# A change to a kernel

A Trainium2 kernel in raw Bass. Each change is traced through the code before it is run; then its result is given, and at the end why.

## The inputs

From the reference program:

~~~python
kernel_name = 'mk_macaron_d1_jaxref_r8_4f4652'
~~~

The reference program's inputs, by name, type and shape:

~~~text
L0_attn_x: float32 [4, 256, 256]
L0_attn_Wr: float32 [256, 256]
L0_attn_Wk: float32 [256, 256]
L0_attn_Wv: float32 [256, 256]
L0_attn_Wg: float32 [256, 256]
L0_attn_Wo: float32 [256, 256]
L0_attn_time_decay: float32 [16, 16]
L0_attn_time_first: float32 [16, 16]
L0_attn_tm_k: float32 [256]
L0_attn_tm_v: float32 [256]
L0_attn_tm_r: float32 [256]
L0_attn_tm_g: float32 [256]
L0_attn_ln_w: float32 [256]
L0_attn_ln_b: float32 [256]
L0_ffn_gate_weight: float32 [16, 256]
L0_ffn_e_score_correction_bias: float32 [16]
L0_ffn_gate_proj: float32 [16, 176, 256]
L0_ffn_up_proj: float32 [16, 176, 256]
L0_ffn_down_proj: float32 [16, 256, 176]
L0_ffn_shared_gate_w: float32 [352, 256]
L0_ffn_shared_up_w: float32 [352, 256]
L0_ffn_shared_down_w: float32 [256, 352]
~~~

## The kernel

This version passes the check below. Parts that the changes do not touch are left out, as marked.

~~~python
from contextlib import ExitStack
import concourse.bass as bass
import numpy as np
from concourse import mybir
F32 = mybir.dt.float32
F32R = mybir.dt.float32r
ALU = mybir.AluOpType
ACT = mybir.ActivationFunctionType
AX_X = mybir.AxisListType.X
P = 128
BATCH, SEQ, C = 4, 256, 256
TOKENS = BATCH * SEQ
HALVES = 2
N = TOKENS // HALVES
HB = BATCH // HALVES
K = C // P
HEADS, D = 16, 16
E, I, GROUPS, TOP_GROUPS, TOP_K, N_SHARED = 16, 176, 4, 2, 6, 2
ROUTE_SCALE = 2.5
EPS = 1e-5
SHARED_TILES = -(-I * N_SHARED // P)
EXPERT_TILES = E * I // P
TILES = SHARED_TILES + EXPERT_TILES
PASSES = 2 * HALVES
STEPS = PASSES * TILES
WCOLS = 2 * K * P + C
TT = N // P
UNITS = K * D
RAW, GR, DR = 3, 3, 5
BR, IR = 2, 3
CR = 3
PR, VR, SR = 3, 4, 3
DOWN_LAG = 2
GU = 2 * K * P
C_HEAD, C_IDENT, C_GATE = 0, P, 2 * P
C_BIAS = C_GATE + K * E
C_RSTE = C_BIAS + E
C_RSTG = C_RSTE + TT * E
C_PAR = C_RSTG + TT * GROUPS
PARAMS = ("time_decay", "time_first", "tm_v", "tm_k", "tm_r", "tm_g", "ln_w", "ln_b")
C_END = C_PAR + K * len(PARAMS)
MIX = ("v", "k", "r", "g")
AT_SPLIT, AT_NORM_B, AT_DECAY = 5, 10, 14
AT_NORM_A, AT_MIX, AT_UNITS, AT_PREP = 2, 3, 6, 7
SLOTS_PER_STEP, SCAN_LAG, READ_LAG, SUM_LAG = 3, 1, 2, 4
SLOTS = UNITS + SUM_LAG
V_AHEAD, CB_AHEAD = 4, 3
AT_OUT = AT_UNITS + -(-SLOTS // SLOTS_PER_STEP)
AT_HALF_OUT = AT_UNITS + (D - 1 + SUM_LAG) // SLOTS_PER_STEP + 1
AT_NORM_O, AT_NORM_F = AT_OUT + 1, AT_OUT + 3
assert AT_NORM_F + 3 < TILES
EARLY, MIDDLE, LATE = range(3)
def norm_places():
    places = {"f1": ((AT_NORM_B, LATE), (AT_NORM_B + 1, MIDDLE))}
    for a in range(HALVES):
        at = TILES * (a + 1)
        places[f"a{a}"] = ((at + AT_NORM_A, EARLY), (at + AT_NORM_A, LATE))
        places[f"o{a}"] = ((at + AT_NORM_O, MIDDLE), (at + AT_NORM_O + 1, EARLY))
        places[f"f{a + 2}"] = ((at + AT_NORM_F, LATE), (at + AT_NORM_F + 1, MIDDLE))
    return places
PLACES = norm_places()
ROUTE_AT = (-1, AT_NORM_B + 2, TILES + AT_NORM_F + 2, 2 * TILES + AT_NORM_F + 2)
def means_at(s, *where):
    return [n for n in PLACES if PLACES[n][0][0] == s and PLACES[n][0][1] in where]
def variances_at(s, *where):
    return [n for n in PLACES if PLACES[n][1][0] == s and PLACES[n][1][1] in where]
def routed_at(s):
    return ROUTE_AT.index(s) if s in ROUTE_AT else None
NORM = {"f0": 0, "f1": 1, "a0": 2, "o0": 3, "f2": 4, "a1": 5, "o1": 6, "f3": 7}
def macaron(nc, x_d, w_d, aw_d, c_d, sums_d, comb_d, out_d):
    ctx = ExitStack()
    with ctx:
        def sb(name, shape, dt=F32):
            return ctx.enter_context(nc.sbuf_tensor(name, shape, dt))
        def pb(name, shape):
            return ctx.enter_context(nc.psum_tensor(name, shape, F32))
        def sem(name):
            return ctx.enter_context(nc.semaphore(name))
        cst = sb("cst", [P, C_END])
        ones_c = sb("ones_c", [P, P])
        sum_j = sb("sum_j", [P, D, P])
        head_ones = cst[:, C_HEAD:C_HEAD + P]
        ident = cst[:, C_IDENT:C_IDENT + P]
        gate_t = cst[:, C_GATE:C_GATE + K * E].rearrange("p (k e) -> p k e", k=K)
        bias = cst[:, C_BIAS:C_BIAS + E]
        def par(name, k):
            at = C_PAR + K * PARAMS.index(name) + k
            return cst[:, at:at + 1]
        eps = sb("eps", [P, 1])
        lam = sb("lam", [P, K])
# ... lines 91 to 98 left out
        w_raw = sb("w_raw", [P, RAW, WCOLS])
        w_hi = sb("w_hi", [P, GR, GU], F32R)
        w_lo = sb("w_lo", [P, GR, GU], F32R)
        d_hi = sb("d_hi", [P, DR, C], F32R)
        d_lo = sb("d_lo", [P, DR, C], F32R)
        h_hi = sb("h_hi", [P, 2, K, N], F32R)
        h_lo = sb("h_lo", [P, 2, K, N], F32R)
        sil = sb("sil", [P, BR, N])
        inter = sb("inter", [P, BR, N])
        in_hi = sb("in_hi", [P, IR, N], F32R)
        in_lo = sb("in_lo", [P, IR, N], F32R)
        cb = sb("cb", [P, CR, N])
        var_t = sb("var_t", [P, N // 32, 32])
        sd = sb("sd", [P, N // 32])
        rsd = sb("rsd", [P, N // 32])
        rstd = sb("rstd", [P, N])
        score = sb("score", [P, TT, E])
        choice = sb("choice", [P, TT, E])
        pair = sb("pair", [P, 2, TT * GROUPS, 2])
        g4 = sb("g4", [P, 8, TT, GROUPS])
        g1 = sb("g1", [P, 8, TT])
        rt = sb("rt", [P, 5, TT, E])
        top8 = sb("top8", [P, TT, 8])
        comb = sb("comb", [P, TT, E])
        comb_t = sb("comb_t", [E, N])
        ha = sb("ha", [P, K, N])
        hf = ha
        xx = sb("xx", [P, K, N])
        xm = sb("xm", [P, 2, K, N])
        xc, sq = xm[:, 0], xm[:, 1]
        xm_hi = sb("xm_hi", [P, 2, K, N], F32R)
        xm_lo = sb("xm_lo", [P, 2, K, N], F32R)
        proj = {m: sb(f"{m}_t", [P, K, N]) for m in MIX}
        vb = sb("vb", [P, VR, N])
        kv = early[:, 0:2 * N].rearrange("p (r t) -> p r t", r=2)
        state = sb("state", [P, SR, N + 1])
        rs = early[:, 2 * N:].rearrange("p (r t) -> p r t", r=PR)
        og, og_hi, og_lo = xm[:, 1], xm_hi[:, 1], xm_lo[:, 1]
        ysb = xm[:, 0]
        Y = pb("Y", [P, K, N])
        G = pb("G", [P, N])
        U = pb("U", [P, N])
        O = pb("O", [P, N])
        A = [pb("A0", [P, N]), pb("A1", [P, N])]
        c_loaded, aw_loaded = sem("c_loaded"), sem("aw_loaded")
        cb_loaded = [sem(f"cb_loaded{i}") for i in range(CR)]
        comb_stored = sem("comb_stored")
        sum_loaded = sem("sum_loaded")
        x_loaded = [sem(f"x_loaded{half}") for half in range(HALVES)]
        w_loaded = [sem(f"w_loaded{i}") for i in range(RAW)]
        ones_set, eps_set, lam_done, decay_done, dt_set, dt_done = (
            sem(n) for n in ("ones_set", "eps_set", "lam_done", "decay_done", "dt_set", "dt_done"))
        state0_set = sem("state0_set")
        aw_hi_done, aw_lo_done = sem("aw_hi_done"), sem("aw_lo_done")
        ln_sum, ln_mean, ln_xc, ln_sq, ln_sqsum, ln_var, ln_turned, ln_sd, ln_rsd, ln_rstd, ln_h = (
            sem(n) for n in ("ln_sum", "ln_mean", "ln_xc", "ln_sq", "ln_sqsum", "ln_var", "ln_turned",
                             "ln_sd", "ln_rsd", "ln_rstd", "ln_h"))
        h_hi_done, h_lo_done = sem("h_hi_done"), sem("h_lo_done")
        w_hi_done, w_lo_done, d_hi_done, d_lo_done = (
            sem(n) for n in ("w_hi_done", "w_lo_done", "d_hi_done", "d_lo_done"))
        g_done, u_done, down_done = sem("g_done"), sem("u_done"), sem("down_done")
        sil_done, up_done, scaled_done = sem("sil_done"), sem("up_done"), sem("scaled_done")
        in_hi_done, in_lo_done, ffn_added = sem("in_hi_done"), sem("in_lo_done"), sem("ffn_added")
        logits_done, tanh_done, route_step, comb_done, comb_tr, comb_t_done = (
            sem(n) for n in ("logits_done", "tanh_done", "route_step", "comb_done", "comb_tr", "comb_t_done"))
        xx_done, xm_done, xm_hi_done, xm_lo_done, proj_mm, proj_out = (
            sem(n) for n in ("xx_done", "xm_done", "xm_hi_done", "xm_lo_done", "proj_mm", "proj_out"))
        gate_sig, ruk_done, r_masked, diag_mm, diag_v = (
            sem(n) for n in ("gate_sig", "ruk_done", "r_masked", "diag_mm", "diag_v"))
        vb_loaded = [sem(f"vb_loaded{i}") for i in range(VR)]
        kv_done, scan_done, rs_done, red_done, o_added, o_gated = (
            sem(n) for n in ("kv_done", "scan_done", "rs_done", "red_done", "o_added", "o_gated"))
        og_hi_done, og_lo_done, wo_mm, y_out, z_step, att_added = (
            sem(n) for n in ("og_hi_done", "og_lo_done", "wo_mm", "y_out", "z_step", "att_added"))
        out_stored = sem("out_stored")
        block = ctx.enter_context(nc.Block())
        def half_x(half):
            return x[:, :, half * N:(half + 1) * N]
        cb_count = {x: ((x % TILES - SHARED_TILES + 1) * P - 1) // I - (x % TILES - SHARED_TILES) * P // I + 1
                    for x in range(STEPS) if x % TILES >= SHARED_TILES}
        def cb_value(s):
            slot = experts_before(s) % CR
            return 16 * sum(c for x, c in cb_count.items() if x <= s and experts_before(x) % CR == slot)
        def over_k(ap):
            return ap.unsqueeze(1).broadcast_to([P, K, N])
        def experts_before(s):
            return s // TILES * EXPERT_TILES + max(0, s % TILES - SHARED_TILES)
        def is_expert(s):
            return s % TILES >= SHARED_TILES
        def slots_of(p, t):
            if p not in (1, 2) or not AT_UNITS <= t < AT_OUT:
                return ()
            first = (t - AT_UNITS) * SLOTS_PER_STEP
            return tuple(n for n in range(first, first + SLOTS_PER_STEP) if n < SLOTS)
        @block.sync
        def _(sp):
            sp.dma_start(half_x(0), x_d[:, :, 0:N]).then_inc(x_loaded[0], 16)
            def load_vb(a, n):
                i = UNITS * a + n
                if n >= UNITS:
                    return
                k, j = divmod(n, D)
                if i >= VR:
                    sp.wait_ge(kv_done, i - VR + 1)
                rows = proj["v"][j::D, k, :]
                sp.dma_start(vb[:, i % VR, :], rows.unsqueeze(1).broadcast_to([P // D, D, N])).then_inc(
                    vb_loaded[i % VR], 16)
            def pieces(s):
                first = (s % TILES - SHARED_TILES) * P
                at = first
                while at < first + P:
                    e = at // I
                    end = min((e + 1) * I, first + P)
                    yield e, at - first, end - first
                    at = end
            def load_cb(s):
                p, t = divmod(s, TILES)
# ... lines 216 to 232 left out
            for s in range(STEPS + V_AHEAD):
                load_cb(s - CB_AHEAD)
                vp, vt = divmod(s - V_AHEAD, TILES)
                if vp in (1, 2) and vt == AT_UNITS:
                    sp.wait_ge(proj_out, K * (len(MIX) * (vp - 1) + 1))
                    for n in range(VR - 1):
                        load_vb(vp - 1, n)
# ... lines 240 to 251 left out
                if s == 3:
                    sp.dma_start(sum_j[:], sums_d).then_inc(sum_loaded, 16)
            for half in range(HALVES):
                for k in range(K):
# ... lines 256 to 259 left out
        def _(pool):
# ... lines 261 to 267 left out
            def split_w(s):
                pool.wait_ge(w_loaded[s % RAW], 16 * (s // RAW + 1))
                pool.wait_ge(w_hi_done, s + 1)
                if s >= GR:
                    pool.wait_ge(u_done, s - GR + 1)
                nc.gpsimd.tensor_tensor(w_lo[:, s % GR, :], w_raw[:, s % RAW, 0:GU],
                                        w_hi[:, s % GR, :].bitcast(F32), ALU.subtract).then_inc(w_lo_done, 1)
            def scale(s):
                n = experts_before(s)
                pool.wait_ge(sil_done, s + 1)
                pool.wait_ge(cb_loaded[n % CR], cb_value(s))
                nc.gpsimd.tensor_tensor(sil[:, s % BR, :], sil[:, s % BR, :], cb[:, n % CR, :],
                                        ALU.mult).then_inc(scaled_done, 1)
            def slot(a, n):
                n -= READ_LAG
                i = UNITS * a + n
                if 0 <= n < UNITS:
                    pool.wait_ge(r_masked, a + 1)
                    pool.wait_ge(scan_done, i + 1)
                    if i >= PR:
                        pool.wait_ge(red_done, i - PR + 1)
                    nc.gpsimd.tensor_tensor(rs[:, i % PR, :], proj["r"][:, n // D, :], state[:, i % SR, 0:N],
                                            ALU.mult).then_inc(rs_done, 1)
            def og_low(a, k):
                pool.wait_ge(og_hi_done, K * a + k + 1)
                nc.gpsimd.tensor_tensor(og_lo[:, k, :], og[:, k, :], og_hi[:, k, :].bitcast(F32),
                                        ALU.subtract).then_inc(og_lo_done, 1)
# ... lines 295 to 313 left out
        def _(act):
            act.dma_start(cst[:], c_d).then_inc(c_loaded, 16)
            def set_decay():
                act.wait_ge(c_loaded, 16)
                nc.scalar.activation(lam[:], cst[:, C_PAR:C_PAR + K], ACT.Exp).then_inc(lam_done, 1)
                act.wait_ge(lam_done, 1)
                nc.scalar.activation(decay[:], lam[:], ACT.Exp, scale=-1.0).then_inc(decay_done, 1)
            def norm_squares(n):
                for k in range(K):
                    act.wait_ge(ln_xc, K * n + k + 1)
                    nc.scalar.activation(sq[:, k, :], xc[:, k, :], ACT.Square).then_inc(ln_sq, 1)
            def norm_root(n):
                act.wait_ge(ln_turned, n + 1)
                if n:
                    act.wait_ge(ln_rsd, n)
                else:
                    act.wait_ge(eps_set, 1)
                nc.scalar.activation(sd[:], var_t[:, :, 0], ACT.Sqrt, bias=eps[:, 0:1]).then_inc(ln_sd, 1)
            def h_high(p):
                act.wait_ge(ln_h, NORM[f"f{p}"] + 1)
                if p >= 2:
                    act.wait_ge(u_done, (p - 1) * TILES)
                nc.scalar.copy(h_hi[:, p % 2], hf[:]).then_inc(h_hi_done, 1)
            def route(p):
                act.wait_ge(logits_done, p + 1)
                if p:
                    act.wait_ge(comb_done, p)
                nc.scalar.activation(score[:], A[0][:, 0:TT * E].rearrange("p (t e) -> p t e", t=TT),
                                     ACT.Tanh, scale=0.5).then_inc(tanh_done, 1)
            def route_out(p):
                act.wait_ge(comb_tr, p + 1)
                if p:
                    act.wait_ge(comb_stored, 16 * p)
                nc.scalar.copy(comb_t[:], A[1][0:E, :]).then_inc(comb_t_done, 1)
            def w_high(s):
                act.wait_ge(w_loaded[s % RAW], 16 * (s // RAW + 1))
                if s >= GR:
                    act.wait_ge(u_done, s - GR + 1)
                nc.scalar.copy(w_hi[:, s % GR, :], w_raw[:, s % RAW, 0:GU]).then_inc(w_hi_done, 1)
            def down_high(s):
                act.wait_ge(w_loaded[s % RAW], 16 * (s // RAW + 1))
                if s >= DR:
                    act.wait_ge(down_done, K * (s - DR + 1))
                nc.scalar.copy(d_hi[:, s % DR, :], w_raw[:, s % RAW, GU:WCOLS]).then_inc(d_hi_done, 1)
            def tile(s):
                act.wait_ge(g_done, s + 1)
                if s >= BR:
                    act.wait_ge(up_done, s - BR + 1)
                nc.scalar.activation(sil[:, s % BR, :], G[:], ACT.Silu).then_inc(sil_done, 1)
            def tile_high(s):
                act.wait_ge(up_done, s + 1)
                if s >= IR:
                    act.wait_ge(down_done, K * (s - IR + 1))
                nc.scalar.copy(in_hi[:, s % IR, :], inter[:, s % BR, :]).then_inc(in_hi_done, 1)
            def mix_high(a, m):
                i = len(MIX) * a + m
                act.wait_ge(xm_done, 2 * (i + 1))
                if i >= 2:
                    act.wait_ge(proj_mm, K * (i - 1))
                if m < 2 and a:
                    act.wait_ge(wo_mm, K * a)
                nc.scalar.copy(xm_hi[:, m % 2], xm[:, m % 2]).then_inc(xm_hi_done, 1)
            def project_out(a, m):
                for k in range(K):
                    i = K * (len(MIX) * a + m) + k
                    act.wait_ge(proj_mm, i + 1)
                    if a:
                        act.wait_ge(o_gated, K)
                    func = ACT.Tanh if MIX[m] == "g" else ACT.Copy
                    nc.scalar.activation(proj[MIX[m]][:, k, :], A[k][:], func,
                                         scale=0.5 if MIX[m] == "g" else 1.0).then_inc(proj_out, 1)
            def og_high(a, k):
                act.wait_ge(o_gated, K * a + k + 1)
                nc.scalar.copy(og_hi[:, k, :], og[:, k, :]).then_inc(og_hi_done, 1)
            def y_copy(a):
                for k in range(K):
                    act.wait_ge(wo_mm, K * a + k + 1)
                    if a:
                        act.wait_ge(ln_xc, K * (NORM["o0"] + 1))
                    nc.scalar.copy(ysb[:, k, :], A[k][:]).then_inc(y_out, 1)
            set_decay()
            norm_squares(0)
# ... lines 396 to 401 left out
            for s in range(STEPS):
# ... lines 403 to 410 left out
                for n in variances_at(s, EARLY, MIDDLE):
                    norm_root(NORM[n])
                if p in (1, 2) and t in (AT_MIX + 2, AT_MIX + 3):
                    project_out(a, 2 * (t - AT_MIX - 2))
                if p in (1, 2) and t == AT_MIX + 2:
                    mix_high(a, 2)
                if (q := routed_at(s)) is not None:
# ... lines 418 to 448 left out
        def _(dve):
            steps = [0]
            def step(ins):
                steps[0] += 1
                ins.then_inc(route_step, 1)
            def so_far():
                dve.wait_ge(route_step, steps[0])
            def norm_source(name):
                kind, i = name[0], int(name[1])
                if kind == "o":
                    dve.wait_ge(y_out, K * (i + 1))
                    return ysb
                if kind == "a":
                    dve.wait_ge(ffn_added, K * (i + 1))
                elif i < 2:
                    dve.wait_ge(x_loaded[i], 16)
                else:
                    dve.wait_ge(att_added, K * (i - 1))
                return half_x(i % HALVES)
            def norm_sum(name):
                n, src = NORM[name], norm_source(name)
                if n:
                    dve.wait_ge(ln_var, n)
                nc.vector.tensor_tensor(sq[:, 0, :], src[:, 0, :], src[:, 1, :], ALU.add).then_inc(ln_sum, 1)
            def norm_center(name):
                n, src = NORM[name], norm_source(name)
                dve.wait_ge(ln_mean, n + 1)
                if n:
                    dve.wait_ge(ln_sq, K * n)
                    dve.wait_ge(ln_h, n)
                for k in range(K):
                    nc.vector.tensor_tensor(xc[:, k, :], src[:, k, :], A[0][:],
                                            ALU.subtract).then_inc(ln_xc, 1)
            def norm_square_sum(name):
                n = NORM[name]
                dve.wait_ge(ln_sq, K * (n + 1))
                nc.vector.tensor_tensor(sq[:, 0, :], sq[:, 0, :], sq[:, 1, :], ALU.add).then_inc(ln_sqsum, 1)
            def norm_turn(name):
                n = NORM[name]
                dve.wait_ge(ln_var, n + 1)
                if n:
                    dve.wait_ge(ln_sd, n)
                nc.vector.transpose(var_t[:].rearrange("p a b -> p (a b)"), A[1][:]).then_inc(ln_turned, 1)
            def norm_scale(name, dst):
# ... lines 493 to 503 left out
                dve.wait_ge(ln_xc, K * (n + 1))
                nc.vector.tensor_tensor(dst, xc, over_k(rstd[:]), ALU.mult).then_inc(ln_h, 1)
            def ffn_scale(p):
                if p:
                    dve.wait_ge(logits_done, p)
                    dve.wait_ge(h_hi_done, p)
                    dve.wait_ge(h_lo_done, p)
                norm_scale(f"f{p}", hf[:])
            def ffn_low(p):
                dve.wait_ge(h_hi_done, p + 1)
                if p >= 2:
                    dve.wait_ge(u_done, (p - 1) * TILES)
                nc.vector.tensor_tensor(h_lo[:, p % 2], hf[:], h_hi[:, p % 2].bitcast(F32),
                                        ALU.subtract).then_inc(h_lo_done, 1)
            def top(values, thr, k, resets, out, t1, t2, cnt):
# ... lines 519 to 525 left out
                step(nc.vector.tensor_tensor_scan(t2.rearrange(flat), resets, t1.rearrange(flat), 0.0,
                                                  ALU.mult, ALU.add))
                so_far()
                step(nc.vector.tensor_tensor(t2, t2, cnt.unsqueeze(2).broadcast_to([P, TT, n]), ALU.add))
                so_far()
                step(nc.vector.scalar_tensor_tensor(out=t1.rearrange(flat), in0=t2.rearrange(flat),
                                                    scalar=float(k), in1=t1.rearrange(flat),
                                                    op0=ALU.is_le, op1=ALU.mult))
                so_far()
                step(nc.vector.tensor_tensor(out, out, t1, ALU.add))
            by_expert = "p t (g i) -> p (t g) i"
            def choose_groups(p):
                dve.wait_ge(tanh_done, p + 1)
                if p:
                    dve.wait_ge(comb_done, p)
                step(nc.vector.tensor_scalar(score[:], score[:], 0.5, 0.5, ALU.mult, ALU.add))
                so_far()
                step(nc.vector.tensor_tensor(choice[:], score[:], bias.unsqueeze(1).broadcast_to([P, TT, E]),
# ... lines 544 to 571 left out
            def choose_experts(p):
# ... lines 573 to 578 left out
                step(nc.vector.tensor_tensor(rt[:, 0].rearrange(by_expert, g=GROUPS),
                                             choice[:].rearrange(by_expert, g=GROUPS), in_group, ALU.mult))
                so_far()
                for tt in range(TT):
                    step(nc.vector.max(out=top8[:, tt, :], in_=rt[:, 0, tt, :]))
                so_far()
            def weigh_experts(p):
                top(rt[:, 0], top8[:, :, TOP_K - 1], TOP_K, cst[:, C_RSTE:C_RSTE + TT * E],
                    rt[:, 1], rt[:, 2], rt[:, 3], g1[:, 5])
                so_far()
                total, scale = g1[:, 5], g1[:, 6]
                step(nc.vector.tensor_tensor(rt[:, 4], rt[:, 1], score[:], ALU.mult))
                so_far()
                step(nc.vector.tensor_reduce(total, rt[:, 4], AX_X, ALU.add))
                so_far()
                step(nc.vector.tensor_scalar(total, total, 1e-20, None, ALU.add))
                so_far()
                step(nc.vector.reciprocal(scale, total))
                so_far()
                step(nc.vector.tensor_tensor(rt[:, 3], rt[:, 4], scale.unsqueeze(2).broadcast_to([P, TT, E]),
                                             ALU.mult))
                so_far()
                if p:
                    dve.wait_ge(comb_tr, p)
                nc.vector.tensor_scalar(comb[:], rt[:, 3], ROUTE_SCALE, None, ALU.mult).then_inc(comb_done, 1)
            def tile(s):
                if is_expert(s):
                    dve.wait_ge(scaled_done, experts_before(s) + 1)
                else:
                    dve.wait_ge(sil_done, s + 1)
                dve.wait_ge(u_done, s + 1)
                if s >= BR:
                    dve.wait_ge(in_lo_done, s - BR + 1)
                nc.vector.tensor_tensor(inter[:, s % BR, :], sil[:, s % BR, :], U[:], ALU.mult).then_inc(up_done, 1)
            def down_low(s):
                dve.wait_ge(d_hi_done, s + 1)
                if s >= DR:
                    dve.wait_ge(down_done, K * (s - DR + 1))
                nc.vector.tensor_tensor(d_lo[:, s % DR, :], w_raw[:, s % RAW, GU:WCOLS],
                                        d_hi[:, s % DR, :].bitcast(F32), ALU.subtract).then_inc(d_lo_done, 1)
            def tile_low(s):
                dve.wait_ge(in_hi_done, s + 1)
                if s >= IR:
                    dve.wait_ge(down_done, K * (s - IR + 1))
                nc.vector.tensor_tensor(in_lo[:, s % IR, :], inter[:, s % BR, :],
                                        in_hi[:, s % IR, :].bitcast(F32), ALU.subtract).then_inc(in_lo_done, 1)
            def add_ffn(p):
                for k in range(K):
                    dve.wait_ge(down_done, K * ((p + 1) * TILES - 1) + k + 1)
                    xk = half_x(p % HALVES)[:, k, :]
                    nc.vector.scalar_tensor_tensor(out=xk, in0=Y[:, k, :], scalar=0.5, in1=xk, op0=ALU.mult,
                                                   op1=ALU.add).then_inc(ffn_added, 1)
            def shift(a):
                h4 = ha[:].rearrange("p k (b t) -> p (k b) t", t=SEQ)
                x4 = xx[:].rearrange("p k (b t) -> p (k b) t", t=SEQ)
                dve.wait_ge(ln_h, NORM[f"a{a}"] + 1)
                nc.vector.tensor_tensor(x4[:, :, 1:SEQ], h4[:, :, 0:SEQ - 1], h4[:, :, 1:SEQ],
                                        ALU.subtract).then_inc(xx_done, 1)
                nc.vector.tensor_tensor(x4[:, :, 0:1], h4[:, :, 1:2], h4[:, :, 0:1],
                                        ALU.subtract).then_inc(xx_done, 1)
            def mix(a, m):
                i = len(MIX) * a + m
                dve.wait_ge(xx_done, 2 * (a + 1))
                if i >= 2:
                    dve.wait_ge(xm_hi_done, i - 1)
                    dve.wait_ge(xm_lo_done, i - 1)
                if m == 1 and a:
                    dve.wait_ge(og_hi_done, K * a)
                    dve.wait_ge(og_lo_done, K * a)
                for k in range(K):
                    nc.vector.scalar_tensor_tensor(
                        out=xm[:, m % 2, k, :], in0=xx[:, k, :], scalar=par(f"tm_{MIX[m]}", k),
                        in1=ha[:, k, :], op0=ALU.mult, op1=ALU.add).then_inc(xm_done, 1)
            def gate(a):
                dve.wait_ge(proj_out, K * len(MIX) * (a + 1))
                nc.vector.tensor_scalar(proj["g"][:], proj["g"][:], 0.5, 0.5, ALU.mult,
                                        ALU.add).then_inc(gate_sig, 1)
            def mix_low(a, m):
                i = len(MIX) * a + m
                dve.wait_ge(xm_hi_done, i + 1)
                if i >= 2:
                    dve.wait_ge(proj_mm, K * (i - 1))
                if m < 2 and a:
                    dve.wait_ge(wo_mm, K * a)
                nc.vector.tensor_tensor(xm_lo[:, m % 2], xm[:, m % 2], xm_hi[:, m % 2].bitcast(F32),
                                        ALU.subtract).then_inc(xm_lo_done, 1)
            def before_units(a):
                dve.wait_ge(proj_out, K * (len(MIX) * a + MIX.index("r") + 1))
                for k in range(K):
                    nc.vector.scalar_tensor_tensor(
                        out=xx[:, k, :], in0=proj["r"][:, k, :], scalar=par("time_first", k),
                        in1=proj["k"][:, k, :], op0=ALU.mult, op1=ALU.mult).then_inc(ruk_done, 1)
                dve.wait_ge(ruk_done, K * (a + 1))
                nc.vector.memset(proj["r"][:].rearrange("p k (b t) -> p (k b) t", t=SEQ)[:, :, 0:1],
                                 0.0).then_inc(r_masked, 1)
            def own_value(a):
                for k in range(K):
                    dve.wait_ge(diag_mm, K * a + k + 1)
                    nc.vector.tensor_tensor(ha[:, k, :], A[k][:], proj["v"][:, k, :],
                                            ALU.mult).then_inc(diag_v, 1)
            def add_diag(a, k):
                i = K * a + k
                dve.wait_ge(red_done, UNITS * a + D * (k + 1))
                dve.wait_ge(diag_v, i + 1)
                nc.vector.tensor_tensor(ysb[:, k, :], O[:], ha[:, k, :], ALU.add).then_inc(o_added, 1)
                dve.wait_ge(o_added, i + 1)
                dve.wait_ge(gate_sig, a + 1)
                nc.vector.tensor_tensor(og[:, k, :], ysb[:, k, :], proj["g"][:, k, :],
                                        ALU.mult).then_inc(o_gated, 1)
            def scan(a, n):
                i = UNITS * a + n
                dve.wait_ge(kv_done, i + 1)
                if i >= SR:
                    dve.wait_ge(rs_done, i - SR + 1)
                nc.vector.tensor_tensor_scan(state[:, i % SR, 1:N + 1], decay_t[:, n // D, :], kv[:, i % 2, :],
                                             0.0, ALU.mult, ALU.add).then_inc(scan_done, 1)
            def outer(a, n):
                i = UNITS * a + n
                if n == 0:
                    dve.wait_ge(proj_out, K * (len(MIX) * a + MIX.index("k") + 1))
                dve.wait_ge(vb_loaded[i % VR], 16 * (i // VR + 1))
                if i >= 2:
                    dve.wait_ge(scan_done, i - 1)
                nc.vector.tensor_tensor(kv[:, i % 2, :], proj["k"][:, n // D, :], vb[:, i % VR, :],
                                        ALU.mult).then_inc(kv_done, 1)
            def slot(a, n):
                if 0 <= n - SCAN_LAG < UNITS:
                    scan(a, n - SCAN_LAG)
                if n < UNITS:
                    outer(a, n)
                if n == D - 1 + SUM_LAG:
                    add_diag(a, 0)
            def out_scale(a):
                norm_scale(f"o{a}", xx[:])
                dve.wait_ge(ln_h, NORM[f"o{a}"] + 1)
                for k in range(K):
                    nc.vector.tensor_scalar(ha[:, k, :], xx[:, k, :], par("ln_w", k), par("ln_b", k),
                                            ALU.mult, ALU.add).then_inc(z_step, 1)
                dve.wait_ge(z_step, K * (a + 1))
                for k in range(K):
                    xk = x[:, k, a * N:(a + 1) * N]
                    nc.vector.tensor_tensor(xk, xk, ha[:, k, :], ALU.add).then_inc(att_added, 1)
            def units_begin():
                dve.wait_ge(dt_done, K)
                dve.wait_ge(state0_set, 1)
                dve.wait_ge(aw_hi_done, 5)
                dve.wait_ge(aw_lo_done, 5)
            def spread_decay():
                dve.wait_ge(decay_done, 1)
                dve.wait_ge(dt_set, 2)
                for k in range(K):
                    nc.vector.tensor_scalar(decay_t[:, k, :], decay_t[:, k, :], decay[:, k:k + 1], None,
                                            ALU.mult).then_inc(dt_done, 1)
            norm_sum("f0")
            norm_center("f0")
# ... lines 734 to 740 left out
            for s in range(STEPS):
                p, t = divmod(s, TILES)
                a, slots = p - 1, slots_of(p, t)
                if p in (1, 2) and t == AT_UNITS:
                    units_begin()
                for n in slots[:2]:
                    slot(a, n)
                if t == DOWN_LAG - 1 and p:
                    add_ffn(p - 1)
                    if p in (1, 2):
# ... lines 751 to 761 left out
                tile(s)
                if p in (1, 2) and t == AT_UNITS:
                    before_units(a)
                for n in slots[2:]:
# ... lines 766 to 777 left out
                if (q := routed_at(s)) is not None:
                    choose_groups(q)
                if (q := routed_at(s - 1)) is not None:
                    weigh_experts(q)
                if p == 0:
                    if t == AT_NORM_B - 1:
                        norm_sum("f1")
                    if 0 <= t - AT_SPLIT < 5:
                        m = t - AT_SPLIT
                        dve.wait_ge(aw_hi_done, m + 1)
                        nc.vector.tensor_tensor(aw_lo[:, m], aw_raw[:, m], aw_hi[:, m].bitcast(F32),
                                                ALU.subtract).then_inc(aw_lo_done, 1)
                    if t == AT_DECAY:
                        spread_decay()
                if p in (1, 2):
                    if t == AT_NORM_A:
                        if a:
                            dve.wait_ge(att_added, K * a)
                        norm_scale(f"a{a}", ha[:])
                        shift(a)
                    if t == AT_MIX:
                        mix(a, 0)
                        mix(a, 1)
                        mix_low(a, 0)
                        mix_low(a, 1)
                    if t == AT_MIX + 1:
                        mix(a, 2)
                        mix(a, 3)
                    if t == AT_MIX + 2:
                        mix_low(a, 2)
                        mix_low(a, 3)
                    if t == AT_PREP:
                        gate(a)
                        own_value(a)
                    if t == AT_OUT - 1:
                        add_diag(a, 1)
                    if t == AT_NORM_O + 1:
                        out_scale(a)
                        norm_sum(f"f{p + 1}")
            add_ffn(PASSES - 1)
        @block.tensor
        def _(pe):
            def three(out, w_h, w_l, m_h, m_l, first, last):
                nc.tensor.matmul(out, w_h, m_h, start=first, stop=False)
                nc.tensor.matmul(out, w_l, m_h, start=False, stop=False)
                return nc.tensor.matmul(out, w_h, m_l, start=False, stop=last)
            def norm_mean(name):
                n = NORM[name]
                pe.wait_ge(ln_sum, n + 1)
                if n:
                    pe.wait_ge(ln_xc, K * n)
                nc.tensor.matmul(A[0][:], ones_c[:], sq[:, 0, :], start=True, stop=True).then_inc(ln_mean, 1)
            def norm_var(name):
                n = NORM[name]
                pe.wait_ge(ln_sqsum, n + 1)
                if n:
                    pe.wait_ge(ln_turned, n)
                nc.tensor.matmul(A[1][:], ones_c[:], sq[:, 0, :], start=True, stop=True).then_inc(ln_var, 1)
            def logits(p):
                pe.wait_ge(ln_h, NORM[f"f{p}"] + 1)
                for tt in range(TT):
                    for k in range(K):
                        mm = nc.tensor.matmul(A[0][:, tt * E:(tt + 1) * E], hf[:, k, tt * P:(tt + 1) * P],
                                              gate_t[:, k, :], start=(k == 0), stop=(k == K - 1))
                mm.then_inc(logits_done, 1)
            def turn_comb(p):
                pe.wait_ge(ln_turned, NORM[f"f{p}"] + 1)
                pe.wait_ge(comb_done, p + 1)
                for tt in range(TT):
                    mm = nc.tensor.transpose(A[1][0:E, tt * P:(tt + 1) * P], comb[:, tt], ident)
                mm.then_inc(comb_tr, 1)
            def gate_up(s, gu):
                p = s // TILES
                bank, done, free = ((G, g_done, sil_done), (U, u_done, up_done))[gu]
                pe.wait_ge(w_lo_done, s + 1)
                if s % TILES == 0:
                    pe.wait_ge(h_hi_done, p + 1)
                    pe.wait_ge(h_lo_done, p + 1)
                if s:
                    pe.wait_ge(free, s)
                for k in range(K):
                    at = (gu * K + k) * P
                    mm = three(bank[:], w_hi[:, s % GR, at:at + P], w_lo[:, s % GR, at:at + P],
                               h_hi[:, p % 2, k, :], h_lo[:, p % 2, k, :], k == 0, k == K - 1)
                mm.then_inc(done, 1)
            def down(s):
                p, t = divmod(s, TILES)
                pe.wait_ge(d_lo_done, s + 1)
                pe.wait_ge(in_hi_done, s + 1)
                pe.wait_ge(in_lo_done, s + 1)
                if t == 0 and p:
                    pe.wait_ge(ffn_added, K * p)
                for c in range(K):
                    cols = slice(c * P, (c + 1) * P)
                    mm = three(Y[:, c, :], d_hi[:, s % DR, cols], d_lo[:, s % DR, cols],
                               in_hi[:, s % IR, :], in_lo[:, s % IR, :], t == 0, t == TILES - 1)
                    mm.then_inc(down_done, 1)
            def project(a, m):
                i = len(MIX) * a + m
                pe.wait_ge(xm_hi_done, i + 1)
                pe.wait_ge(xm_lo_done, i + 1)
                pe.wait_ge(aw_lo_done, m + 1)
                for c in range(K):
                    if m == 0:
                        pe.wait_ge(ln_turned, NORM[f"a{a}"] + 1)
                    else:
                        pe.wait_ge(proj_out, K * (i - 1) + c + 1)
                    for k in range(K):
                        cols = slice(c * P, (c + 1) * P)
                        mm = three(A[c][:], aw_hi[:, m, k, cols], aw_lo[:, m, k, cols],
                                   xm_hi[:, m % 2, k, :], xm_lo[:, m % 2, k, :], k == 0, k == K - 1)
                    mm.then_inc(proj_mm, 1)
            def diag(a):
                pe.wait_ge(ruk_done, K * (a + 1))
                for k in range(K):
                    pe.wait_ge(proj_out, K * len(MIX) * (a + 1))
                    nc.tensor.matmul(A[k][:], head_ones, xx[:, k, :], start=True, stop=True).then_inc(diag_mm, 1)
            def slot(a, n):
                n -= SUM_LAG
                if not 0 <= n < UNITS:
                    return
                i = UNITS * a + n
                k, j = divmod(n, D)
                pe.wait_ge(rs_done, i + 1)
                if j == 0 and K * a + k:
                    pe.wait_ge(o_added, K * a + k)
                nc.tensor.matmul(O[:], sum_j[:, j, :], rs[:, i % PR, :], start=(j == 0),
                                 stop=(j == D - 1)).then_inc(red_done, 1)
            def out_project(a):
                pe.wait_ge(diag_v, K * (a + 1))
                for k in range(K):
                    pe.wait_ge(og_hi_done, K * a + k + 1)
                    pe.wait_ge(og_lo_done, K * a + k + 1)
                    for c in range(K):
                        cols = slice(c * P, (c + 1) * P)
                        mm = three(A[c][:], aw_hi[:, 4, k, cols], aw_lo[:, 4, k, cols],
                                   og_hi[:, k, :], og_lo[:, k, :], k == 0, k == K - 1)
                        if k == K - 1:
                            mm.then_inc(wo_mm, 1)
            def others(s, where):
                p, t = divmod(s, TILES)
                a = p - 1
                for n in means_at(s, where):
                    if n[0] != "o":
                        pe.wait_ge(tanh_done, p + 1)
                    norm_mean(n)
                for n in variances_at(s, where):
                    if n[0] != "o":
                        pe.wait_ge(comb_t_done, p + 1)
                    norm_var(n)
                if where == MIDDLE and (q := routed_at(s)) is not None:
                    logits(q)
                if where == LATE and (q := routed_at(s - 2)) is not None:
                    turn_comb(q)
                if where != EARLY and p in (1, 2) and t in (AT_MIX + 2, AT_MIX + 3):
                    project(a, 2 * (t - AT_MIX - 2) + (where == LATE))
                if where == LATE and p in (1, 2):
                    if t == AT_PREP:
                        pe.wait_ge(sum_loaded, 16)
                        diag(a)
                    if t == AT_OUT:
                        out_project(a)
            pe.wait_ge(ones_set, 1)
            norm_mean("f0")
            norm_var("f0")
            pe.wait_ge(c_loaded, 16)
            logits(0)
            for s in range(STEPS + DOWN_LAG):
                p, t = divmod(s, TILES)
                a, slots = p - 1, slots_of(p, t)
                if s < STEPS:
                    gate_up(s, 0)
                    others(s, EARLY)
                for n in slots[:1]:
                    slot(a, n)
                if s >= DOWN_LAG:
                    down(s - DOWN_LAG)
                if s >= STEPS:
                    continue
                others(s, MIDDLE)
                for n in slots[1:2]:
                    slot(a, n)
                gate_up(s, 1)
                for n in slots[2:]:
                    slot(a, n)
                others(s, LATE)
def constants():
    c = np.zeros((P, C_END), np.float32)
    head = np.arange(P) // D
    c[:, C_HEAD:C_HEAD + P] = head[:, None] == head[None, :]
    c[:, C_IDENT:C_IDENT + P] = np.eye(P)
    sums = np.zeros((P, D, P), np.float32)
    for j in range(D):
        sums[:, j, :] = (head[:, None] == head[None, :]) & (np.arange(P) % D == j)[None, :]
    c[:, C_RSTE:C_RSTE + TT * E] = np.arange(TT * E) % E != 0
    c[:, C_RSTG:C_RSTG + TT * GROUPS] = np.arange(TT * GROUPS) % GROUPS != 0
    return c, sums
def kernel(**inputs):
# ... lines 976 to 980 left out
    def rows(shared, routed):
        return np.concatenate([shared, pad, routed.reshape(E * I, C)])
# ... lines 983 to 985 left out
    w = np.concatenate([gate.reshape(TILES, P, K * P), up.reshape(TILES, P, K * P), down], axis=2)
    aw = np.stack([a[f"attn_W{m}"].T.reshape(K, P, C).transpose(1, 0, 2) for m in (*MIX, "o")], axis=1)
    c, sums = constants()
    c[:, C_GATE:C_GATE + K * E] = a["ffn_gate_weight"].T.reshape(K, P, E).transpose(1, 0, 2).reshape(P, K * E)
# ... lines 990 to 994 left out
    for name, v in (("x", x), ("w", w), ("aw", aw), ("consts", c), ("sums", sums)):
        v = np.ascontiguousarray(v)
        arrays[f"in_{name}_dram"] = v
        args.append(nc.dram_tensor(f"in_{name}_dram", v.shape, mybir.dt.from_np(v.dtype), kind="ExternalInput").ap())
    args.append(nc.dram_tensor("comb_dram", (E, N), F32, kind="Internal").ap())
    args.append(nc.dram_tensor("out_0_dram", (P, K, TOKENS), F32, kind="ExternalOutput").ap())
# ... lines 1001 to 1005 left out
~~~

## The check

Each version is built for the chip and then run in the instruction-level simulator with its race detector on. The run must end, and the outputs must be finite and agree with the reference within bounds. A version can fail by a data race, a semaphore race, a deadlock, NaN or inf, wrong values, a read of memory that it has not written, or a refusal by the build. The simulator fills memory that was never written with NaN and refuses most reads of bytes that still belong to an earlier tile. The race detector takes semaphore waits and drains, with what follows from them, as order. Queue order serves between TensorE's matmuls and transposes, except in the row-tile case below; on another engine it does not order a compute instruction's write after an earlier compute instruction's read, whatever the distance. It also counts as data races, when nothing orders them, two engines on one PSUM bank and 32-partition quadrant, reads included; two matmuls from different row tiles of one tiling mode into one bank and quadrant; and two Pool instructions in which different Q7 cores both read or both write the same 16 partitions, the cores being counted from each operand's start partition. A wait on an engine's compute instruction covers its earlier compute instructions. Most reads of SBUF or PSUM bytes last written under another tensor's name are refused, padding included.

## Change 1, to the kernel above

~~~diff
--- before.py
+++ after.py
@@ -136,10 +136,10 @@
         og, og_hi, og_lo = xm[:, 1], xm_hi[:, 1], xm_lo[:, 1]
         ysb = xm[:, 0]
         Y = pb("Y", [P, K, N])
-        G = pb("G", [P, N])
-        U = pb("U", [P, N])
-        O = pb("O", [P, N])
+        G = [pb("G0", [P, N]), pb("G1", [P, N])]
+        U = [pb("U0", [P, N]), pb("U1", [P, N])]
         A = [pb("A0", [P, N]), pb("A1", [P, N])]
+        O = A[1]
         c_loaded, aw_loaded = sem("c_loaded"), sem("aw_loaded")
         cb_loaded = [sem(f"cb_loaded{i}") for i in range(CR)]
         comb_stored = sem("comb_stored")
@@ -359,7 +359,7 @@
                 act.wait_ge(g_done, s + 1)
                 if s >= BR:
                     act.wait_ge(up_done, s - BR + 1)
-                nc.scalar.activation(sil[:, s % BR, :], G[:], ACT.Silu).then_inc(sil_done, 1)
+                nc.scalar.activation(sil[:, s % BR, :], G[s % 2][:], ACT.Silu).then_inc(sil_done, 1)
             def tile_high(s):
                 act.wait_ge(up_done, s + 1)
                 if s >= IR:
@@ -609,7 +609,7 @@
                 dve.wait_ge(u_done, s + 1)
                 if s >= BR:
                     dve.wait_ge(in_lo_done, s - BR + 1)
-                nc.vector.tensor_tensor(inter[:, s % BR, :], sil[:, s % BR, :], U[:], ALU.mult).then_inc(up_done, 1)
+                nc.vector.tensor_tensor(inter[:, s % BR, :], sil[:, s % BR, :], U[s % 2][:], ALU.mult).then_inc(up_done, 1)
             def down_low(s):
                 dve.wait_ge(d_hi_done, s + 1)
                 if s >= DR:
@@ -671,11 +671,9 @@
                 dve.wait_ge(ruk_done, K * (a + 1))
                 nc.vector.memset(proj["r"][:].rearrange("p k (b t) -> p (k b) t", t=SEQ)[:, :, 0:1],
                                  0.0).then_inc(r_masked, 1)
-            def own_value(a):
-                for k in range(K):
-                    dve.wait_ge(diag_mm, K * a + k + 1)
-                    nc.vector.tensor_tensor(ha[:, k, :], A[k][:], proj["v"][:, k, :],
-                                            ALU.mult).then_inc(diag_v, 1)
+            def own_value(a, k):
+                dve.wait_ge(diag_mm, K * a + k + 1)
+                nc.vector.tensor_tensor(ha[:, k, :], A[0][:], proj["v"][:, k, :], ALU.mult).then_inc(diag_v, 1)
             def add_diag(a, k):
                 i = K * a + k
                 dve.wait_ge(red_done, UNITS * a + D * (k + 1))
@@ -808,7 +806,8 @@
                         mix_low(a, 3)
                     if t == AT_PREP:
                         gate(a)
-                        own_value(a)
+                    if AT_PREP <= t < AT_PREP + K:
+                        own_value(a, t - AT_PREP)
                     if t == AT_OUT - 1:
                         add_diag(a, 1)
                     if t == AT_NORM_O + 1:
@@ -853,11 +852,11 @@
                 if s % TILES == 0:
                     pe.wait_ge(h_hi_done, p + 1)
                     pe.wait_ge(h_lo_done, p + 1)
-                if s:
-                    pe.wait_ge(free, s)
+                if s >= 2:
+                    pe.wait_ge(free, s - 1)
                 for k in range(K):
                     at = (gu * K + k) * P
-                    mm = three(bank[:], w_hi[:, s % GR, at:at + P], w_lo[:, s % GR, at:at + P],
+                    mm = three(bank[s % 2][:], w_hi[:, s % GR, at:at + P], w_lo[:, s % GR, at:at + P],
                                h_hi[:, p % 2, k, :], h_lo[:, p % 2, k, :], k == 0, k == K - 1)
                 mm.then_inc(done, 1)
             def down(s):
@@ -887,11 +886,13 @@
                         mm = three(A[c][:], aw_hi[:, m, k, cols], aw_lo[:, m, k, cols],
                                    xm_hi[:, m % 2, k, :], xm_lo[:, m % 2, k, :], k == 0, k == K - 1)
                     mm.then_inc(proj_mm, 1)
-            def diag(a):
-                pe.wait_ge(ruk_done, K * (a + 1))
-                for k in range(K):
-                    pe.wait_ge(proj_out, K * len(MIX) * (a + 1))
-                    nc.tensor.matmul(A[k][:], head_ones, xx[:, k, :], start=True, stop=True).then_inc(diag_mm, 1)
+            def diag(a, k):
+                pe.wait_ge(sum_loaded, 16)
+                pe.wait_ge(ruk_done, K * a + k + 1)
+                pe.wait_ge(proj_out, K * len(MIX) * (a + 1))
+                if k:
+                    pe.wait_ge(diag_v, K * a + k)
+                nc.tensor.matmul(A[0][:], head_ones, xx[:, k, :], start=True, stop=True).then_inc(diag_mm, 1)
             def slot(a, n):
                 n -= SUM_LAG
                 if not 0 <= n < UNITS:
@@ -899,8 +900,11 @@
                 i = UNITS * a + n
                 k, j = divmod(n, D)
                 pe.wait_ge(rs_done, i + 1)
-                if j == 0 and K * a + k:
-                    pe.wait_ge(o_added, K * a + k)
+                if j == 0:
+                    pe.wait_ge(sum_loaded, 16)
+                    pe.wait_ge(proj_out, K * len(MIX) * (a + 1))
+                    if k:
+                        pe.wait_ge(o_added, K * a + k)
                 nc.tensor.matmul(O[:], sum_j[:, j, :], rs[:, i % PR, :], start=(j == 0),
                                  stop=(j == D - 1)).then_inc(red_done, 1)
             def out_project(a):
@@ -932,9 +936,8 @@
                 if where != EARLY and p in (1, 2) and t in (AT_MIX + 2, AT_MIX + 3):
                     project(a, 2 * (t - AT_MIX - 2) + (where == LATE))
                 if where == LATE and p in (1, 2):
-                    if t == AT_PREP:
-                        pe.wait_ge(sum_loaded, 16)
-                        diag(a)
+                    if AT_PREP <= t < AT_PREP + K:
+                        diag(a, t - AT_PREP)
                     if t == AT_OUT:
                         out_project(a)
             pe.wait_ge(ones_set, 1)
~~~

### Trace

1. The hunks in order.
 - PSUM: `G` and `U` become lists of two banks each. The separate `O` goes, and `O = A[1]`.
 - ACT `tile` reads `G[s % 2]`.
 - DVE `tile` reads `U[s % 2]`.
 - `own_value(a, k)` handles one k and reads `A[0]` only; it writes `ha[:, k]` and increments `diag_v`.
 - The DVE loop calls it at t = AT_PREP and AT_PREP+1.
 - `gate_up` waits `free >= s - 1` from s = 2 and writes `bank[s % 2]`.
 - `diag(a, k)` writes `A[0]`, with waits on `sum_loaded`, `ruk_done`, `proj_out` and `diag_v`.
 - PE `slot` at j = 0 waits `sum_loaded` and `proj_out`, and waits `o_added` only if k.
 - The PE loop calls `diag` over two steps.

2. Constants. SHARED_TILES = ceil(352/128) = 3, EXPERT_TILES = 2816/128 = 22, TILES = 25. UNITS = 32, SLOTS = 36, AT_UNITS = 6, AT_PREP = 7, AT_OUT = 6 + 12 = 18, AT_NORM_O = 19, AT_NORM_F = 21.

3. Does PSUM still fit? One [P, 512] F32 tensor is 2 KiB, a bank. Y takes 2, G 2, U 2, A 2: 8 banks. The Trainium skill's PSUM page gives 8 banks per partition, so the space is exactly filled.

4. Is `G[s % 2]` free when it is rewritten? At s = 2 bank 0 is written after `sil_done >= 1`, the read of tile 0. At s = 3 bank 1 follows `sil_done >= 2`. At s = 43 bank 1 follows `sil_done >= 42`, which is tile 41, the previous user of bank 1. At s = 99 it is 98, tile 97. U does the same with `up_done`. ACT `tile(s)` waits `g_done >= s + 1` and DVE waits `u_done >= s + 1`. Closed by `pe.wait_ge(free, s - 1)`.

5. Does the looser wait expose w_hi or sil? `w_high` and `split_w` wait `u_done`, which PE increments itself. `sil` is guarded by `up_done >= s - BR + 1` on ACT. Neither rested on the PE's wait.

6. Is `A[0]` free for diag k = 0 at t = 7 LATE? PE waits `proj_out >= 8(a+1)`, all eight ACT copies of that a, so every read of the projections in A0 and A1 has ended. For k = 1 at t = 8 it waits `diag_v >= 2a + 1`, which DVE gives after reading A0 for k = 0. `xx[:, k]` is covered by `ruk_done >= 2a + k + 1`, with increments in k order on one engine. Closed.

7. Can the split chain deadlock? DVE at the end of t = 7 waits `diag_mm >= 2a + 1`, issued by PE at t = 7 LATE. Before that point PE needs `rs_done` for units 0 and 1 (slots 4 and 5), whose scans are in DVE slots 1 and 2, at t = 6. PE at t = 8 LATE needs `diag_v` from DVE at t = 7, and DVE at t = 8 needs that matmul. PE's gate_up(8, 1) precedes it and needs only `up_done` of tile 6 of the pass. No printed cycle.

8. When does the O accumulation start in A1? Unit 0 is PE slot 4, at t = 7 MIDDLE; the matmul has `start=True` after `proj_out >= 8(a+1)`, so ACT has read project m = 3, c = 1. Unit 16 starts k = 1 at slot 20, t = 12, after `o_added >= 2a + 1`, given by `add_diag(a, 0)` having read O. The bank clear at each start meets no other open group, since diag now uses A0 only. Closed by those two waits.

9. Do other users of A1 fall within t = 7 to 17? `norm_var` of a is at t = 2 LATE, of o at t = 20, of f at t = 22. `turn_comb` for q = 2 is at s = 25 + 23 + 2 = 50, pass 2 t = 0, and for q = 3 at s = 75. None is inside, and at s = 52 `comb_t_done >= 3` precedes the A1 write. No conflict there.

10. Who closes the accumulation of k = 1? Unit 31 is slot 35, at t = 17. DVE calls `add_diag(a, 1)` at `t == AT_OUT - 1` = 17, near the step's end. It waits `red_done >= 32a + 32`, then reads `O[:]`, which is now A1, and increments `o_added` to 2a + 2; `o_gated` 2a + 2 follows.

11. What does `out_project(a)` wait for at t = 18 LATE? First `diag_v >= 2(a+1)`: own values from t = 7 and 8, long before. Then for k = 0: `og_hi_done >= 2a + 1` and `og_lo_done >= 2a + 1`. These follow `o_gated >= 2a + 1`, from `add_diag(a, 0)` at t = 12. Then c = 0 writes A0, and c = 1 writes `A[c]` = A1 with `start` true. The waits for 2a + 2, which would imply the O read of `add_diag(a, 1)`, come only in the k = 1 trip, after A1 has been overwritten.

12. Does something else on PE order it? With a = 0, s = 43: `gate_up` waits `sil_done >= 42` and `up_done >= 42`, that is tile 41 (t = 16); DVE `add_diag(0, 1)` sits after tile 42. Even the old value, 43, would be tile 42, before `add_diag`. `down(41)` waits `d_lo_done >= 42`, `in_hi_done >= 42`, `in_lo_done >= 42`, all of tile t = 16. `w_lo_done >= 44` is Pool's split of step 43, which needs w_hi and the weight load. No `slot` runs at t = 18. `o_added` is not waited for there.

13. Could left-out placements of `og_high`, `og_low`, `tile_low` or `down_low` give the order by chance? The ACT, Pool and DVE loop lines are partly left out. For cover, one of the awaited increments would have to be queued after work on `og` of k = 1; increments for t = 16 tiles and for weights of t = 18 naturally sit earlier. The printed lines give no such edge.

14. What does the unordered pair amount to? DVE reads bank A1, all partitions, while TensorE writes it. The PSUM page says that PE writes and VectorE reads in one bank and quadrant collide, and wants a semaphore guard per bank. In time, gate_up and down matmuls after unit 31 probably let the read finish first, so values may come out right, yet between two engines the detector takes only waits and drains, with what follows from them, as order.

15. Later uses: `y_copy` waits `wo_mm`, and `norm_var("o0")` at t = 20 comes after `ln_sqsum`, itself after `y_out`. These hold.

16. Weighing: the doubled banks, the split diag and the opening of the accumulation are all closed by waits. The sharing of A1 between O and `out_project` is not: the k = 0, c = 1 matmul has no wait on the read in `add_diag(a, 1)`. The forecast is a reported data race on that bank, in pass 1, with only an unseen queue placement able to hide it.

Verdict before the run: it fails with a data race (chance of passing: 13 in 100).

### Result

The version failed with a data race.

~~~text
PsumBankConflict: PSUM bank conflict (core 0): DVE READ(A1) and the earlier PE WRITE(A1) both use PSUM bank 7, partitions 0-31, and nothing orders them: the earlier instruction is PE instruction #897 and engine DVE is only synchronized with PE instructions through #874.
Prior Instruction I-6349 :  PE Matmult out=[dt.float32@A1_set:[[512, 128], [1, 512]]] in=[dt.float32r@xm_hi_set+1024:[[2048, 128], [1, 512]], dt.float32r@aw_lo_set+2176:[[2560, 128], [1, 128]]] start_tensor_calc=False stop_tensor_calc=False tile_size=(128, 128) tile_position=(0, 0) 
Current Instruction I-3936 : DVE TensorTensor wait:S[diag_v]>=2 out=[dt.float32@xm_set+512:[[2048, 128], [1, 512]]] in=[dt.float32@A1_set:[[512, 128], [1, 512]], dt.float32@ha_set+512:[[1024, 128], [1, 512]]] op=AluOpType.add  update:S[o_added]++1
~~~

## Trying a fix

Step 11 found it. I-3936, writing xm_set+512, is `add_diag(0, 1)` reading A1. I-6349, with aw_lo_set+2176 = 4*512 + 128, is `out_project(0)` at k = 0, c = 1. `O = A[1]` created the pair; PE needs `o_added >= 2a + 2` before that write.

~~~diff
--- before.py
+++ after.py
@@ -910,4 +910,5 @@
             def out_project(a):
                 pe.wait_ge(diag_v, K * (a + 1))
+                pe.wait_ge(o_added, K * (a + 1))
                 for k in range(K):
                     pe.wait_ge(og_hi_done, K * a + k + 1)
~~~

`o_added` counts both reads of `O` in each `a`, so the added wait orders the second before PE writes A1. It adds no new circular wait: the k = 1 trip already waited, through `og_hi_done`, for work after that read, and the k = 0 matmuls signal nothing. PSUM stays at eight banks. The remaining risk is a second race in pass 2 or in left-out lines that the first stop hid. Chance of passing: 88 in 100.

The patched version passed the check.

The pass confirms that the read left uncovered in `add_diag(a, 1)` was the fault, and that no second one hid behind it under this check; the patched version was not run on a chip. The patch cures the race with slightly more order than needed: placed before the loops, the wait also holds the three k = 0, c = 0 matmuls into A0, giving up their possible overlap with that read.

## Why change 1 failed

The rule that decides the case is that two engines may not use one PSUM bank and quadrant unordered; the check states it and the Trainium skill's PSUM page gives the reason. Before the change, `O` had its own bank, and A1's last read, in `own_value`, was covered by `pe.wait_ge(diag_v, K * (a + 1))`. The fault is real on a chip too: for accesses that overlap, that page reports a collision error with wrong data, and a write landing first destroys the sum.

The trace in hindsight. The forecast before the first run was right, by the right cause; step 11 decided it. The patched version's pass agrees with the closings of steps 4, 6 and 8.

Step 7 is false in "needs only `up_done` of tile 6 of the pass": `gate_up` also has `pe.wait_ge(w_lo_done, s + 1)`, 34 at s = 33.

Step 14 guessed that the matmuls "probably let the read finish first". The message lists the PE write as the earlier instruction, so that guess did not hold in this run.

Step 13 rested on left-out queue placements; the message settles that none gave an order.

To carry over. When an accumulator is moved into a PSUM bank whose same quadrants another matmul group reuses, check that the group's first write there is ordered after the accumulator's last read, trip by trip: a wait in the k = 1 trip comes too late for the c = 1 write of k = 0.
